# A change to a kernel

A Trainium2 kernel in raw Bass. Each change is traced through the code before it is run; then its result is given, and at the end why.

## The inputs

From the reference program:

~~~python
kernel_name = 'mk_audio_tower_d2_tok_audfeat1024_r4_049f2f'
~~~

The reference program's inputs, by name, type and shape:

~~~text
x: float32 [8, 750, 256]
L0_attn_Wq: float32 [16, 256]
L0_attn_bq: float32 [16]
L0_attn_Wk: float32 [16, 256]
L0_attn_bk: float32 [16]
L0_attn_Wv: float32 [16, 256]
L0_attn_bv: float32 [16]
L0_ffn_w_gate: float32 [704, 256]
L0_ffn_w_up: float32 [704, 256]
L0_ffn_w_down: float32 [256, 704]
L1_attn_attn_circuit_params: float32 [16, 16]
L1_attn_ffn_circuit_params: float32 [16]
L1_attn_w1: float32 [1024, 16]
L1_attn_b1: float32 [1024]
L1_attn_w2: float32 [256, 1024]
L1_attn_b2: float32 [256]
L1_attn_gamma1: float32 [256]
L1_attn_beta1: float32 [256]
L1_attn_gamma2: float32 [256]
L1_attn_beta2: float32 [256]
L1_ffn_Wg: float32 [8, 256]
L1_ffn_routing_bias: float32 [8]
L1_ffn_W1: float32 [8, 682, 256]
L1_ffn_W2: float32 [8, 682, 256]
L1_ffn_W3: float32 [8, 256, 682]
L1_ffn_Ws1: float32 [682, 256]
L1_ffn_Ws2: float32 [682, 256]
L1_ffn_Ws3: float32 [256, 682]
~~~

## The kernel

This version passes the check below. Parts that the changes do not touch are left out, as marked.

~~~python
from contextlib import ExitStack
import concourse.bass as bass
from concourse import mybir
F32 = mybir.dt.float32
F32R = mybir.dt.float32r
I32 = mybir.dt.int32
ALU = mybir.AluOpType
ACT = mybir.ActivationFunctionType
AX = mybir.AxisListType
P = 128
D = 256
KD = D // P
TILES = 24
CT = 4
CHUNKS = TILES // CT
CW = CT * P
TOK = TILES * P
HD = 16
KS = 66
FI = 704
FK = 6
# ... lines 22 to 27 stand in the diff
HID = 682
HK = 6
HT = HID - (HK - 1) * P
LOW = P // 2
# ... lines 32 to 39 left out
ARENA = TILES * D + 2 * KD * TOK + 4 * (W12 + W3) + 2 * HK * CW + W12 + W3 + SCRATCH
# ... lines 41 to 45 left out
class Order:
    def __init__(self, eng, sem):
        self.eng, self.sem, self.total, self.base, self.k = eng, sem, 0, 0, 0
    def enter(self, i, per):
        self.base, self.per, self.k = self.total + i * per, per, 0
    def leave(self, rounds):
        assert self.k == self.per, (self.k, self.per)
        self.total += rounds * self.per
        self.base, self.k = self.total, 0
    def step(self, ins, alone=None):
        self.k += 1
        ins.then_inc(self.sem, 1)
        self.eng.wait_ge(self.sem, self.base + self.k)
        if alone is not None:
            self.eng.sem_inc(alone, 1)
    def settle(self):
        self.total += self.k
        self.base, self.k = self.total, 0
def tower(nc, x_rows, x_cols, wqkv, bqkv, w_gu, w_dn, cos_w1, cos_w2, vecs, wg, rbias,
          ident_in, before_in, e_w12, e_w3, out):
    ctx = ExitStack()
    with ctx:
# ... lines 68 to 72 left out
        wqkv_sb = sb("wqkv_sb", [P, KD, 3 * HD])
        bqkv_sb = sb("bqkv_sb", [P, 3 * HD])
# ... lines 75 to 77 left out
        before = sb("before", [P, EXPERTS, EXPERTS])
# ... lines 79 to 85 left out
        gates = sb("gates", [P, TILES, EXPERTS])
        weights = sb("weights", [P, TILES, EXPERTS])
        row_top = sb("row_top", [P, TILES])
# ... lines 89 to 95 left out
        U0 = H0 + TILES * D
        C0 = U0 + 2 * KD * TOK
        R0 = C0 + 2 * (2 * W12 + 2 * W3) + 2 * HK * CW
# ... lines 99 to 101 left out
        h = at("h", H0, [P, TILES, D])
        u_hi = at("u_hi", U0, [P, KD, TOK], F32R)
        u_lo = at("u_lo", U0 + KD * TOK, [P, KD, TOK], F32R)
        kT = at("kT", U0, [P, TOK], F32R)
        qT = at("qT", U0 + TOK, [P, TOK], F32R)
        o = C0
        def nxt(name, shape, dt=F32):
            nonlocal o
            n = 1
            for s in shape[1:]:
                n *= s
            t = at(name, o, shape, dt)
            o += -(-n // 8) * 8
            return t
        xT = [nxt(f"xT{i}", [P, KD, CW]) for i in range(2)]
# ... lines 117 to 119 left out
        ln1T = nxt("ln1T", [P, KD, CW])
        qkv = nxt("qkv", [P, CT, 3 * HD])
        kq_pack = nxt("kq_pack", [P, 2, CT, 3 * HD])
        seg_max = nxt("seg_max", [P, CT])
# ... lines 124 to 133 stand in the diff
        wq_e = nxt("wq_e", [P, 4 * D])
        wq_t = nxt("wq_t", [P, 4 * D])
        wq_s = nxt("wq_s", [P, 3, 64])
        assert o <= R0
        raw_ffn = at("raw_ffn", R0, [P, 11 * D + 2 * FI])
# ... lines 139 to 141 left out
        wgu = [nxt(f"wgu_{x}", [P, KD, 2 * FI], F32R) for x in ("hi", "lo")]
# ... lines 143 to 145 left out
        xqT = [nxt(f"xqT_{x}", [P, KD, CW], F32R) for x in ("hi", "lo")]
        hqT = [nxt(f"hqT_{x}", [P, FK, P], F32R) for x in ("hi", "lo")]
        rT = [nxt(f"rT_{x}", [P, FT, 2 * P], F32R) for x in ("hi", "lo")]
        qcT = nxt("qcT", [P, CW], F32R)
# ... lines 150 to 163 left out
        f_t = nxt("f_t", [P, FI])
        g_t = nxt("g_t", [P, FI])
# ... lines 166 to 175 left out
        hid = [nxt(f"hid_{x}", [P, HK, CW], F32R) for x in ("hi", "lo")]
        assert o == R0
        o = S0
        act_t = nxt("act_t", [P, 2, CW])
        prod_t = nxt("prod_t", [P, 2, CW])
        gate_rel = nxt("gate_rel", [P, TILES, EXPERTS])
        gate_exp = nxt("gate_exp", [P, TILES, EXPERTS])
        assert o <= END
        o = R0 - 2 * HK * CW
        beats = nxt("beats", [P, TILES, EXPERTS, EXPERTS])
        ties = nxt("ties", [P, TILES, EXPERTS, EXPERTS])
        ps = ctx.enter_context(nc.psum_tensor("ps", [P, 8, 512], F32))
        psf = ps[:, :, :].rearrange("p b n -> p (b n)")
        names = """consts_loaded xT0_loaded xT1_loaded rows0_loaded rows1_loaded ffn_loaded w12c_loaded
# ... lines 190 to 196 stand in the diff
        qc_ready qcT_ps qcT_ready rel_ps rel_hi rel_lo w2_ready w2_used
        u_ready uT_ps uT_f32 uT_hi gate_ps gate_used gate_rel_ready gate_exp_ready weights_ready
        w_hi w_split h12_ready silu_done pair_free hid_hi hid_ready acc_ready acc_used""".split()
        names += [f"{what}_{kind}" for kind in NORMS for what in ("var", "rstd")]
        s = {n: sem(n) for n in names}
        block = ctx.enter_context(nc.Block())
        def stage_end(eng, n):
            eng.drain().then_inc(s["stage_done"], 1)
            eng.wait_ge(s["stage_done"], 5 * n)
        def wait_alone(eng, sem, value):
            eng.wait_ge(sem, value)
            eng.sem_inc(s["waited"], 1)
# ... lines 209 to 212 left out
        def segments(eng, scores, step):
            scores(0, 0)
            step(0, 0, True, False, True)
            with eng.Fori(0, CHUNKS // 2 - 1) as k:
                step(2 * k + 1, 1, True, True, True)
# ... lines 218 to 223 stand in the diff
            with eng.Fori(2, CHUNKS) as i:
                step(i, True, True, True)
            step(CHUNKS, False, True, True)
            step(CHUNKS + 1, False, False, True)
# ... lines 228 to 232 left out
        def each_expert(eng, body):
            body(0, 0, True)
            with eng.Fori(0, EXPERTS // 2 - 1) as i:
# ... lines 236 to 248 left out
        def _(sp):
# ... lines 250 to 253 left out
            def load_chunk(c, u):
                sp.dma_start(xT[u][:, :, :], x_cols[bass.ds(c, 1)].rearrange("a p k t -> p (a k) t")).then_inc(s[f"xT{u}_loaded"], 16)
                sp.dma_start(h[:, bass.ds(c * CT, CT), :],
                             x_rows[bass.ds(c, 1)].rearrange("a p t d -> p (a t) d")).then_inc(s[f"rows{u}_loaded"], 16)
            load_chunk(0, 0)
            load_chunk(1, 1)
            with sp.Fori(1, CHUNKS // 2) as i:
                for u in range(2):
                    wait_alone(sp, s[f"rows{u}_loaded"], 16 * i)
                    wait_alone(sp, s["scores_ready"], 2 * i)
                    load_chunk(2 * i + u, u)
            sp.dma_start(raw_ffn[:, 0:11 * D], w_gu).then_inc(s["ffn_loaded"], 16)
            sp.dma_start(raw_ffn[:, 11 * D:], w_dn).then_inc(s["ffn_loaded"], 16)
# ... lines 267 to 273 stand in the diff
                sp.dma_start(raw_w3[:, :, :], e_w3[bass.ds(e, 1)].rearrange("a p k n -> p (a k) n")).then_inc(s["raw_loaded"], 16)
            load_expert(0)
            with sp.Fori(1, EXPERTS + 1) as e:
                sp.wait_ge(s["w_split"], e * CHUNKS)
                load_expert(e)
            with sp.Fori(0, CHUNKS) as c:
                sp.wait_ge(s["acc_used"], (EXPERTS * CHUNKS + 1 + c) * CT + 1)
                sp.dma_start(out[bass.ds(c, 1)].rearrange("a p t d -> p (a t) d"),
                             h[:, bass.ds(c * CT, CT), :]).then_inc(s["stored"], 16)
            sp.wait_ge(s["stored"], 16 * CHUNKS)
        @block.gpsimd
        def _(pool):
            nc.gpsimd.memset(neg_half[:, :], -0.5).then_inc(s["neg_half_ready"], 1)
            pool.wait_ge(s["neg_half_ready"], 1)
# ... lines 288 to 294 stand in the diff
                    if not there:
                        continue
                    nm = norms[kind]
                    pool.wait_ge(s["var_" + kind], c + 1)
                    ins = nc.gpsimd.tensor_tensor(nm["rstd"][:, :], nm["var_eps"][:, :], neg_half[:, :], ALU.pow)
                    if kind in ACT_NORMS:
                        ins.then_inc(s["pool_order"], 1)
                        pool.wait_ge(s["pool_order"], shifts_before(i, kind) + 1)
                        ins = nc.gpsimd.tensor_tensor(shift[kind][:, :], neg_mean[kind][:, :], nm["rstd"][:, :], ALU.mult)
                    ins.then_inc(s["rstd_" + kind], 1)
            def shifts_before(i, kind):
                if kind == "y1":
# ... lines 307 to 313 stand in the diff
            act.sem_inc(s["packsT_ready"], 1)
            act.wait_ge(s["packs_zeroed"], 1)
            def segment_scores(i, u):
                act.wait_ge(s["negmax_ready"], i + 1)
                for t in range(CT):
                    ins = A(p_seg[:, t, :], ps[:, 0, t * P:(t + 1) * P], ACT.Exp, bias=seg_max[:, t:t + 1],
                            scale=1.0 / 16, accum_out=seg_sum[:, t:t + 1])
                ins.then_inc(s["probs_ready"], 1)
            def segment_step(i, u, att, proj, ahead):
                if att:
                    act.wait_ge(s["probsT_ps"], i + 1)
                    A(pT_seg[:, :, :].rearrange("p a b -> p (a b)"), ps[:, 1, :], ACT.Copy).then_inc(s["probsT_ready"], 1)
                if proj:
                    c = i - 1
                    act.wait_ge(s["lnT_ps"], c + 1)
                    A(ln1T[:, :, :], ps[:, 4:6, :], ACT.Copy).then_inc(s["lnT_ready"], 1)
                if ahead:
                    segment_scores(i + 1, 1 - u)
                if proj:
                    act.wait_ge(s["packsT_ps"], c + 1)
                    A(kT[0:48, bass.ds(c * CW, CW)], ps[0:48, 7, :], ACT.Copy)
# ... lines 335 to 360 stand in the diff
                A(hi, src, ACT.Copy).then_inc(s["wT_hi"], 1)
            act.wait_ge(s["w12c_loaded"], 64)
            act.wait_ge(s["w1p_zeroed"], 1)
            for g, rows in ((0, HD + 1), (1, HD + 1), (2, HD)):
                A(w1p[32 * g:32 * g + rows, :], raw_w1[32 * g:32 * g + rows, :], ACT.Copy)
            A(w2s[0][:, :, :], raw_w2[:, :, :], ACT.Copy).then_inc(s["w12c_hi"], 1)
            def ffn_steps(c):
                def silu(t):
                    act.wait_ge(s["gu_ready"], CT * c + t + 1)
                    A(g_t[:, :], psf[:, 1024:1024 + FI], ACT.Silu).then_inc(s["silu_ready"], 1)
                def hidden_hi(t):
                    act.wait_ge(s["hqT_ps"], CT * c + t + 1)
                    A(hqT[0][:, :, :], psf[:, 0:FK * P].rearrange("p (k n) -> p k n", k=FK), ACT.Copy).then_inc(s["hqT_hi"], 1)
                return silu, hidden_hi
            def circuit_steps(c):
                def cosine(j):
                    d = t_c[:, :, :] if j == 0 else t_c[:, :, 0:HD]
                    act.wait_ge(s["red_ready"], 2 * c + j + 1)
                    A(d, d, ACT.Abs).then_inc(s["act_order"], 1)
                    act.wait_ge(s["act_order"], 2 * c + j + 1)
                    A(d, d, ACT.Sin, bias=half_pi[:, :], scale=-1.0).then_inc(s["cos_ready"], 1)
                def relu(j):
                    act.wait_ge(s["rel_ps"], FT * c + j + 1)
                    f = 2 * (j % 4)
                    A(rT[0][:, f:f + 2, :].rearrange("p f n -> p (f n)"), ps[:, 5 + j % 2, :], ACT.Relu).then_inc(s["rel_hi"], 1)
                return cosine, relu
            def normalise(kind, dst, c):
                act.wait_ge(s["rstd_" + kind], c + 1)
                for t in range(CT):
                    ins = A(dst[:, t, :], h[:, bass.ds(c * CT + t, 1), :].rearrange("p a d -> p (a d)"), ACT.Identity,
                            bias=shift[kind][:, t:t + 1], scale=norms[kind]["rstd"][:, t:t + 1])
                return ins
            def step(i, X, Y, Z):
                silu, hidden_hi = ffn_steps(i)
                cosine, relu = circuit_steps(i - 1)
                y, z = i - 1, i - 2
                if Y:
                    normalise("y1", t_a, y).then_inc(s["y1_normed"], 1)
                if X:
                    act.wait_ge(s["xqT_ps"], i + 1)
                    A(xqT[0][:, :, :], ps[:, 0:2, :], ACT.Copy).then_inc(s["xqT_hi"], 1)
                if Y:
                    if Z:
                        act.wait_ge(s["tc_free"], z + 1)
                    act.wait_ge(s["y1_normed"], y + 1)
                    A(t_c[:, :, :], t_a[:, :, :], ACT.Identity, bias=to_round[:, 0:1], scale=INV_TWO_PI).then_inc(s["turns_ready"], 1)
                    act.wait_ge(s["turns_ready"], 2 * y + 1)
                    A(t_c[:, :, :], t_c[:, :, :], ACT.Identity, bias=to_round[:, 1:2]).then_inc(s["turns_ready"], 1)
                if X:
                    silu(0)
                if Z:
                    normalise("z2", x1, z).then_inc(s["u_ready"], 1)
                if Y:
                    cosine(0)
                if Z:
                    act.wait_ge(s["uT_ps"], z + 1)
                    A(xa[:, :, :].rearrange("p a b -> p (a b)"), psf[:, 5 * 512:7 * 512], ACT.Copy).then_inc(s["uT_f32"], 1)
                    A(u_hi[:, :, bass.ds(z * CW, CW)], ps[:, 5:7, :], ACT.Copy).then_inc(s["uT_hi"], 1)
                if X:
                    silu(1)
                    hidden_hi(0)
                if Y:
                    cosine(1)
                if Y:
                    act.wait_ge(s["qcT_ps"], i)
                    A(qcT[0:QC, :], ps[0:QC, 5, :], ACT.Copy).then_inc(s["qcT_ready"], 1)
                for t in range(3):
                    if Y:
                        relu(2 * t)
                        relu(2 * t + 1)
                    if X:
                        if t < 2:
                            silu(t + 2)
                        hidden_hi(t + 1)
                if Y:
# ... lines 436 to 442 stand in the diff
                for dst, src, w in PARTS(u, 0):
                    ins = A(dst[:, bass.ds(c * w, w)], src[:, bass.ds(c * w, w)], ACT.Copy)
                ins.then_inc(s["w_hi"], 1)
            def expert(x, u, then_split):
                with act.Fori(0, CHUNKS) as c:
                    m = x * CHUNKS + c
                    for k in range(HK):
# ... lines 450 to 453 left out
                        A(act_t[0:r, k % 2, :], ps[0:r, 2 * (k % 2), :], ACT.Silu).then_inc(s["silu_done"], 1)
# ... lines 455 to 460 left out
            with act.Fori(0, CHUNKS) as c:
# ... lines 462 to 464 left out
        def _(dve):
            V = nc.vector
            od = Order(dve, s["dve_order"])
            V.memset(kT[0:96, :].bitcast(F32), 0.0)
            V.memset(qT[0:96, :].bitcast(F32), 0.0)
# ... lines 470 to 472 left out
            od.step(V.memset(v1[:, :, HD:HD + 1], 1.0))
            V.memset(kT[64:66, :].bitcast(F32), 1.0).then_inc(s["packs_zeroed"], 1)
            od.settle()
            for name in ("o_used", "gu_used", "acc_used"):
                dve.sem_inc(s[name], 1)
            dve.wait_ge(s["consts_loaded"], 16 * 7)
            def norm_stats(kind, src, var_sem):
# ... lines 480 to 482 left out
                od.step(ins, s["waited"])
# ... lines 484 to 489 left out
            def normalise(kind, dst, src, rstd_sem, n):
                nm = norms[kind]
                dve.wait_ge(s[rstd_sem], n)
                for t in range(CT):
                    ins = V.tensor_scalar(dst(t), src(t), nm["mv"][:, t, 0:1], nm["rstd"][:, t:t + 1], ALU.subtract, ALU.mult)
                return ins
            def segment_scores(i, u):
                dve.wait_ge(s["scores_ready"], i + 1)
                od.step(V.reduce_max(seg_rec[:, :], ps[:, 0, :].rearrange("p (a b) -> p a b", a=CT), AX.X))
                V.tensor_scalar(seg_max[:, :], seg_rec[:, :], -1.0 / 16, None, ALU.mult).then_inc(s["negmax_ready"], 1)
            def segment_step(i, u, att, proj, ahead):
                if proj:
                    c = i - 1
                    hp = h[:, bass.ds(c * CT, CT), :]
                    norm_stats("x", lambda t: hp[:, t, :], "var_ready")
                    normalise("x", lambda t: ln1[:, t, :], lambda t: hp[:, t, :], "rstd_ready", c + 1).then_inc(s["ln_ready"], 1)
                if att:
                    dve.wait_ge(s["attn_ready"], i + 1)
                    od.step(V.reciprocal(seg_rec[:, :], seg_sum[:, :]))
                    for t in range(CT):
                        hv = h[:, bass.ds(i * CT + t, 1), :].rearrange("p a d -> p (a d)")
                        ins = V.tensor_scalar(hv, psf[:, 1024 + t * D:1024 + (t + 1) * D], seg_rec[:, t:t + 1], None, ALU.mult)
                    od.step(ins, s["waited"])
                if ahead:
                    segment_scores(i + 1, 1 - u)
                if proj:
                    dve.wait_ge(s["qkv_ready"], c + 1)
                    od.step(V.tensor_tensor(qkv[:, :, :], ps[:, 6, 0:CT * 48].rearrange("p (t n) -> p t n", t=CT),
                                            bqkv_sb[:, :].unsqueeze(1).to_broadcast([P, CT, 48]), ALU.add))
                    q, k = qkv[:, :, 0:HD], qkv[:, :, HD:2 * HD]
                    qp, kp = kq_pack[:, 0], kq_pack[:, 1]
                    V.tensor_copy(qp[:, :, 0:HD].bitcast(F32R), q)
                    V.tensor_copy(kp[:, :, 0:HD].bitcast(F32R), k)
                    V.tensor_copy(qp[:, :, HD:2 * HD].bitcast(F32R), q)
                    V.tensor_copy(v1[:, bass.ds(c * CT, CT), 0:HD], qkv[:, :, 2 * HD:3 * HD])
                    od.step(V.tensor_copy(kp[:, :, 2 * HD:3 * HD].bitcast(F32R), k))
                    V.tensor_tensor(qp[:, :, 2 * HD:3 * HD], q, qp[:, :, 0:HD], ALU.subtract)
                    V.tensor_tensor(kp[:, :, HD:2 * HD], k, kp[:, :, 0:HD], ALU.subtract).then_inc(s["packs_ready"], 1)
            segment_scores(0, 0)
            segment_step(0, 0, True, False, True)
            od.settle()
            with dve.Fori(0, CHUNKS // 2 - 1) as k:
                od.enter(k, 2 * 7)
                segment_step(2 * k + 1, 1, True, True, True)
                segment_step(2 * k + 2, 0, True, True, True)
            od.leave(CHUNKS // 2 - 1)
            segment_step(CHUNKS - 1, 1, True, True, False)
# ... lines 537 to 553 stand in the diff
                wide = lambda t: t.unsqueeze(2).to_broadcast([P, nb, BLK])
                eng_od.step(V.tensor_reduce(am, v(src), AX.X, ALU.max, apply_absolute_value=True))
                V.tensor_scalar(scl, am, 1.0 / 6, 1e-12, ALU.mult, ALU.max)
                eng_od.step(V.tensor_scalar(rec, am, (1.0 + 2.0 ** -22) / 6, 1e-12, ALU.mult, ALU.max))
                eng_od.step(V.reciprocal(am, rec))
                eng_od.step(V.tensor_tensor(v(dst), v(src), wide(am), ALU.mult))
                eng_od.step(V.tensor_scalar(e.bitcast(I32), dst.bitcast(I32), 0x7F800000, None, ALU.bitwise_and))
                eng_od.step(V.tensor_scalar(cc, e, 1.0, 1.5 * 2.0 ** 22, ALU.max, ALU.mult))
# ... lines 562 to 585 stand in the diff
                hi, lo, src = WT(g)
                V.tensor_tensor(lo, src, hi.bitcast(F32), ALU.subtract).then_inc(s["wT_free"], 1)
            dve.wait_ge(s["w12c_hi"], 1)
            od.step(V.memset(qc_pack[:, :, :], 0.0))
            V.memset(qc_pack[:, :, HD:HD + 1], 1.0)
            V.memset(qc_pack[:, :, 32 + HD:33 + HD], 1.0)
            V.tensor_tensor(w2s[1][:, :, :], raw_w2[:, :, :], w2s[0][:, :, :].bitcast(F32), ALU.subtract)
# ... lines 593 to 596 left out
            V.tensor_tensor(b2p[32:33, :], vec_sb[32:33, 4, :], b2p[32:33, :].bitcast(F32), ALU.subtract)
            od.step(V.tensor_tensor(w1p[32:33 + HD, :], raw_w1[32:33 + HD, :], w1p[32:33 + HD, :].bitcast(F32), ALU.subtract))
            od.settle()
            flat = lambda t: t[:, :, :].rearrange("p a b -> p (a b)")
            tiles = lambda b: lambda t: b[:, t, :]
            def ffn_steps(c):
                def product(t):
                    n = CT * c + t
                    dve.wait_ge(s["silu_ready"], n + 1)
                    V.tensor_tensor(f_t[:, :], g_t[:, :], psf[:, 1024 + FI:1024 + 2 * FI], ALU.mult).then_inc(s["gu_used"], 1)
                    dve.wait_ge(s["gu_used"], n + 2)
                    quantise(f_t[:, :], f_t[:, :], flat(xe)[:, 0:FI], flat(xc)[:, 0:FI], q_s, FI // BLK, od).then_inc(s["hq_ready"], 1)
                def hidden_lo(t):
# ... lines 610 to 612 left out
                    V.tensor_tensor(hqT[1][:, :, :], psf[:, 0:FK * P].rearrange("p (k n) -> p k n", k=FK),
                                    hqT[0][:, :, :].bitcast(F32), ALU.subtract).then_inc(s["hqT_ready"], 1)
                return product, hidden_lo
            def add_down(c, t):
                wait_alone(dve, s["dn_ready"], CT * c + t + 1)
                hv = h[:, bass.ds(c * CT + t, 1), :].rearrange("p a d -> p (a d)")
                return V.tensor_tensor(hv, psf[:, 768:1024], hv, ALU.add)
# ... lines 620 to 632 left out
            def affine_norm(kind, dst, src, gamma, beta, c, read_sem=None):
                nm = norms[kind]
                dve.wait_ge(s["rstd_" + kind], c + 1)
                for t in range(CT):
                    ins = V.scalar_tensor_tensor(dst[:, t, :], src[:, t, :], nm["mv"][:, t, 0:1], vec_sb[:, gamma, :], ALU.subtract, ALU.mult)
# ... lines 638 to 645 left out
            def step(i, X, Y, Z):
# ... lines 647 to 651 left out
                if Y:
                    od.step(add_down(y, CT - 1), s["waited"])
                    norm_stats("y1", tiles(hy), "var_y1")
                if X:
                    od.step(normalise("x", tiles(xa), tiles(hx), "rstd_x", i + 1))
                    quantise(flat(xa), flat(xa), flat(xe), flat(xc), q_s, 64, od).then_inc(s["xq_ready"], 1)
# ... lines 658 to 661 left out
                if X:
                    dve.wait_ge(s["xqT_hi"], i + 1)
                    V.tensor_tensor(xqT[1][:, :, :], ps[:, 0:2, :], xqT[0][:, :, :].bitcast(F32), ALU.subtract).then_inc(s["xqT_ready"], 1)
                if Z:
                    od.step(affine_norm("z1", x1, t_c, 2, 3, z, "tc_free"))
                    od.step(V.tensor_tensor(hz, hz, x1[:, :, :], ALU.add), s["waited"])
# ... lines 668 to 671 left out
                if X:
                    product(0)
                if Y:
                    running_products(t_c[:, :, :].rearrange("p t (g d) -> p (t g) d", d=HD), y, 0)
                    od.step(V.tensor_tensor(t_c[:, :, :], t_c[:, :, :], t_a[:, :, :], ALU.add))
                    norm_stats("y2", tiles(t_c), "var_y2")
                if Z:
                    dve.wait_ge(s["uT_hi"], z + 1)
                    cols = bass.ds(z * CW, CW)
                    V.tensor_tensor(u_lo[:, :, cols], flat(xa).rearrange("p (k n) -> p k n", k=KD), u_hi[:, :, cols].bitcast(F32), ALU.subtract)
                cs = t_c[:, :, 0:HD]
                if Y:
                    od.step(affine_norm("y2", x1, t_c, 0, 1, y))
                    od.step(V.tensor_scalar(cs, x1[:, :, 0:HD], INV_TWO_PI, ROUND, ALU.mult, ALU.add))
                    od.step(V.tensor_scalar(cs, cs, ROUND, None, ALU.subtract))
                    less_turns(cs, cs, x1[:, :, 0:HD], t_b[:, :, 0:HD])
                if X:
                    hidden_lo(0)
                if Z:
                    dve.wait_ge(s["gate_ps"], z + 1)
                    V.tensor_tensor(gates[:, bass.ds(z * CT, CT), :], ps[:, 7, 0:CT * EXPERTS].rearrange("p (t e) -> p t e", t=CT),
                                    rb_sb[:, :].unsqueeze(1).to_broadcast([P, CT, EXPERTS]), ALU.add).then_inc(s["gate_used"], 1)
                if Y:
                    running_products(cs, y, 1)
                    V.tensor_copy(qc_pack[:, :, 0:HD].bitcast(F32R), cs)
                    od.step(V.tensor_copy(qc_pack[:, :, 32:32 + HD].bitcast(F32R), cs))
                    V.tensor_tensor(qc_pack[:, :, 64:64 + HD], cs, qc_pack[:, :, 0:HD], ALU.subtract).then_inc(s["qc_ready"], 1)
                def relu_lo(j):
# ... lines 700 to 702 left out
                    V.scalar_tensor_tensor(lo, ps[:, 5 + j % 2, :], 0.0, hi.bitcast(F32), ALU.max, ALU.subtract).then_inc(s["rel_lo"], 1)
                for t in range(3):
                    if X:
# ... lines 706 to 712 left out
                    if X:
# ... lines 714 to 719 left out
            od.settle()
            with dve.Fori(2, CHUNKS) as i:
                od.enter(i - 2, 71)
                step(i, True, True, True)
            od.leave(CHUNKS - 2)
# ... lines 725 to 731 stand in the diff
                            ALU.subtract).then_inc(s["gate_rel_ready"], 1)
            all4 = [P, TILES, EXPERTS, EXPERTS]
            g_j = gates[:, :, :].unsqueeze(2).to_broadcast(all4)
            g_e = gates[:, :, :].unsqueeze(3).to_broadcast(all4)
            V.tensor_tensor(beats[:, :, :, :], g_j, g_e, ALU.is_gt)
            od.step(V.tensor_tensor(ties[:, :, :, :], g_j, g_e, ALU.is_equal))
            od.step(V.tensor_tensor(ties[:, :, :, :], ties[:, :, :, :], before[:, :, :].unsqueeze(1).to_broadcast(all4), ALU.mult))
            od.step(V.tensor_tensor(beats[:, :, :, :], beats[:, :, :, :], ties[:, :, :, :], ALU.add))
            od.step(V.reduce_sum(weights[:, :, :], beats[:, :, :, :], AX.X))
# ... lines 741 to 743 left out
            od.step(V.reduce_sum(row_top[:, :], weights[:, :, :], AX.X))
            od.step(V.reciprocal(row_top[:, :], row_top[:, :]))
            V.tensor_tensor(weights[:, :, :], weights[:, :, :], row_top[:, :].unsqueeze(2).to_broadcast([P, TILES, EXPERTS]),
                            ALU.mult).then_inc(s["weights_ready"], 1)
            dve.wait_ge(s["weights_ready"], 1)
            def split_lo(u, c):
                for (dst, src, w), (hi, _, _) in zip(PARTS(u, 1), PARTS(u, 0)):
                    part = bass.ds(c * w, w)
                    ins = V.tensor_tensor(dst[:, part], src[:, part], hi[:, part].bitcast(F32), ALU.subtract)
                ins.then_inc(s["w_split"], 1)
            def expert(x, u, then_split):
                with dve.Fori(0, CHUNKS) as c:
                    m = x * CHUNKS + c
                    for k in range(HK):
# ... lines 758 to 767 left out
                        V.tensor_tensor(lo, prod_t[0:r, k % 2, :], hid[0][0:r, k, :].bitcast(F32), ALU.subtract).then_inc(s["hid_ready"], 1)
# ... lines 769 to 772 left out
                    for t in range(CT):
                        hv = h[:, bass.ds(c * CT + t, 1), :].rearrange("p a d -> p (a d)")
                        if isinstance(x, int) and x == 0:
                            ins = V.tensor_tensor(hv, ps[:, 4 + t, 0:D], hv, ALU.add)
                        else:
                            w = weights[:, bass.ds(c * CT + t, 1), bass.ds(x - 1, 1)].rearrange("p a e -> p (a e)")
                            ins = V.scalar_tensor_tensor(hv, ps[:, 4 + t, 0:D], w, hv, ALU.mult, ALU.add)
                        ins.then_inc(s["acc_used"], 1)
            with dve.Fori(0, CHUNKS) as c:
# ... lines 782 to 785 left out
        def _(pe):
            M = nc.tensor.matmul
            def T(outp, in_, rows=P):
                return nc.tensor.transpose(outp, in_, ident[0:rows, 0:rows])
            pe.wait_ge(s["consts_loaded"], 16 * 7)
            pe.sem_inc(s["p_used"], 2)
            def segment_scores(i, u):
# ... lines 793 to 795 left out
                for t in range(CT):
                    for k in range(KD):
                        x = xT[u][:, k, t * P:(t + 1) * P]
                        ins = M(ps[:, 0, t * P:(t + 1) * P], x, x, start=k == 0, stop=k == KD - 1)
                ins.then_inc(s["scores_ready"], 1)
            def segment_step(i, u, att, proj, ahead):
                c = i - 1
                if att:
                    pe.wait_ge(s["probs_ready"], i + 1)
                    for t in range(CT):
                        ins = T(ps[:, 1, t * P:(t + 1) * P], p_seg[:, t, :])
                    ins.then_inc(s["probsT_ps"], 1)
                    pe.wait_ge(s["probsT_ready"], i + 1)
                    for t in range(CT):
                        ins = M(psf[:, 1024 + t * D:1024 + (t + 1) * D], pT_seg[:, t, :],
                                h[:, bass.ds(i * CT + t, 1), :].rearrange("p a d -> p (a d)"), start=True, stop=True)
                    ins.then_inc(s["attn_ready"], 1)
                if proj:
                    pe.wait_ge(s["ln_ready"], c + 1)
                    for k in range(KD):
                        for t in range(CT):
                            ins = T(ps[:, 4 + k, t * P:(t + 1) * P], ln1[:, t, k * P:(k + 1) * P])
                    ins.then_inc(s["lnT_ps"], 1)
                if ahead:
                    segment_scores(i + 1, 1 - u)
                if proj:
                    pe.wait_ge(s["lnT_ready"], c + 1)
                    pe.wait_ge(s["packsT_ready"], c + 1)
                    for t in range(CT):
                        for k in range(KD):
                            ins = M(ps[:, 6, t * 48:(t + 1) * 48], ln1T[:, k, t * P:(t + 1) * P], wqkv_sb[:, k, :],
# ... lines 827 to 829 left out
                    for t in range(CT):
                        T(ps[0:48, 7, t * P:(t + 1) * P], kq_pack[:, 1, t, :])
                        ins = T(ps[0:48, 6, t * P:(t + 1) * P], kq_pack[:, 0, t, :])
# ... lines 833 to 876 stand in the diff
                if g < 6:
                    k, j0 = g // 3, 4 * (g % 3)
                    for j in range(j0, min(j0 + 4, 11)):
                        ins = T(ps[:, g % 4, (j - j0) * P:(j - j0 + 1) * P], raw_ffn[:, j * D + k * P:j * D + (k + 1) * P])
                else:
                    for a in range(2):
                        k = 2 * (g - 6) + a
                        r = min(P, FI - k * P)
                        for n in range(2):
                            c0 = 11 * D + n * FI + k * P
                            ins = T(ps[0:r, g % 4, a * D + n * P:a * D + (n + 1) * P], raw_ffn[:, c0:c0 + r])
                ins.then_inc(s["wT_ps"], 1)
            pe.wait_ge(s["wT_free"], 9)
            def ffn_steps(c):
                def gate_up(t):
                    tt = slice(t * P, (t + 1) * P)
                    pe.wait_ge(s["gu_used"], CT * c + t + 1)
                    for b in range(3):
                        w = min(512, 2 * FI - 512 * b)
# ... lines 896 to 900 left out
                def hidden(t):
                    pe.wait_ge(s["hq_ready"], CT * c + t + 1)
                    for k in range(FK):
                        r = min(P, FI - k * P)
                        ins = T(psf[0:r, k * P:(k + 1) * P], f_t[:, k * P:k * P + r])
                    ins.then_inc(s["hqT_ps"], 1)
                def down(t):
                    pe.wait_ge(s["hqT_ready"], CT * c + t + 1)
                    for k in range(FK):
                        r = min(P, FI - k * P)
                        ins = mm3(psf[:, 768:1024], hqT[0][0:r, k, :], hqT[1][0:r, k, :], wdn[0][0:r, k, :], wdn[1][0:r, k, :],
# ... lines 912 to 914 left out
            def circuit_steps(c):
                def rel(j):
                    if j >= 2:
                        pe.wait_ge(s["rel_lo"], FT * c + j - 1)
                    for a in range(2):
                        f = 2 * (j % 4) + a
                        ins = M(ps[:, 5 + j % 2, a * 256:(a + 1) * 256], w1p[0:QC, f * P:(f + 1) * P],
                                qcT[0:QC, (j // 4) * 256:(j // 4 + 1) * 256], start=True, stop=True)
                    ins.then_inc(s["rel_ps"], 1)
                def w2(hf):
# ... lines 925 to 927 left out
                    elif not isinstance(c, int) or c > 0:
                        pe.wait_ge(s["gate_used"], c)
                    for t in range(2):
# ... lines 931 to 933 left out
                        ins = M(ps[:, 7, t * D:(t + 1) * D], ones2[0:64, :], b2p[0:64, :], start=False, stop=True)
                    ins.then_inc(s["w2_ready"], 1)
                return rel, w2
            def step(i, X, Y, Z):
# ... lines 938 to 940 left out
                if X:
                    pe.wait_ge(s["xq_ready"], i + 1)
                    for k in range(KD):
                        for t in range(CT):
                            ins = T(ps[:, k, t * P:(t + 1) * P], xa[:, t, k * P:(k + 1) * P])
                    ins.then_inc(s["xqT_ps"], 1)
                if X:
                    pe.wait_ge(s["xqT_ready"], i + 1)
                    gate_up(0)
                if Z:
                    pe.wait_ge(s["u_ready"], z + 1)
                    for k in range(KD):
                        for t in range(CT):
                            ins = T(ps[:, 5 + k, t * P:(t + 1) * P], x1[:, t, k * P:(k + 1) * P])
                    ins.then_inc(s["uT_ps"], 1)
                if X:
                    gate_up(1)
                if Z:
                    pe.wait_ge(s["uT_f32"], z + 1)
                    uTc = xa[:, :, :].rearrange("p a b -> p (a b)").rearrange("p (k n) -> p k n", k=KD)
                    for t in range(CT):
                        for k in range(KD):
                            ins = M(ps[:, 7, t * EXPERTS:(t + 1) * EXPERTS], uTc[:, k, t * P:(t + 1) * P], wg_sb[:, k, :],
                                    start=k == 0, stop=k == KD - 1)
                    ins.then_inc(s["gate_ps"], 1)
                if X:
                    hidden(0)
                if Y:
# ... lines 969 to 971 left out
                    for t in range(CT):
                        ins = T(ps[0:QC, 5, t * P:(t + 1) * P], qc_pack[:, t, :])
# ... lines 974 to 977 left out
                if X:
# ... lines 979 to 984 left out
                if X:
# ... lines 986 to 992 left out
                if X:
# ... lines 994 to 997 left out
                    rel(7)
                if X:
                    down(3)
# ... lines 1001 to 1007 stand in the diff
                with pe.Fori(0, CHUNKS) as c:
                    m = x * CHUNKS + c
                    cols = bass.ds(c * CW, CW)
# ... lines 1011 to 1020 left out
                    for k in range(HK):
                        pe.wait_ge(s["hid_ready"], m * HK + k + 1)
                        for t in range(CT):
# ... lines 1024 to 1027 left out
                            else:
                                M(ps[:, 4 + t, 0:D], hid[0][:, k, tt], w["w3"][0][:, k, :], start=False, stop=False)
                                ins = M(ps[:, 4 + t, 0:D], hid[0][0:LOW, k, tt], w["w3"][1][0:LOW, k, :],
# ... lines 1031 to 1033 left out
def kernel(**inputs):
# ... lines 1035 to 1040 left out
    B, S, _ = f("x").shape
# ... lines 1042 to 1046 left out
    cols = c(x.reshape(CHUNKS, CW, KD, P).transpose(0, 3, 2, 1))
# ... lines 1048 to 1051 left out
    def expert(w1, w2, w3):
        w12 = np.zeros((D, W12_COLS), np.float32)
        tail = 2 * FULL
        w12[:, :FULL], w12[:, FULL:tail] = w1[:FULL].T, w2[:FULL].T
        w12[:, tail:tail + HT], w12[:, tail + LOW:tail + LOW + HT] = w1[FULL:].T, w2[FULL:].T
        wo = np.zeros((HK * P, D), np.float32)
        wo[:HID] = w3.T
        wo[FULL + LOW:FULL + LOW + HT] = w3.T[FULL:]
# ... lines 1060 to 1062 left out
    wqkv = np.concatenate([f("L0_attn_Wq"), f("L0_attn_Wk"), f("L0_attn_Wv")]).T
# ... lines 1064 to 1083 left out
~~~

## The check

Each version is built for the chip and then run in the instruction-level simulator with its race detector on. The run must end, and the outputs must be finite and agree with the reference within bounds. A version can fail by a data race, a semaphore race, a deadlock, NaN or inf, wrong values, a read of memory that it has not written, or a refusal by the build. The simulator fills memory that was never written with NaN and refuses most reads of bytes that still belong to an earlier tile.

## Change 1, to the kernel above

~~~diff
--- before.py
+++ after.py
@@ -22,6 +22,8 @@
 BLK = 16
 NF = 1024
 FT = NF // P
+NJ = TILES // 2
+MAXG = 8
 QC = 2 * 32 + HD
 EXPERTS = 8
 TOPK = 4
@@ -124,10 +126,10 @@
         seg_sum = nxt("seg_sum", [P, CT])
         seg_rec = nxt("seg_rec", [P, CT])
         v1 = nxt("v1", [P, TILES, HD + 1])
-        q_st = [nxt(f"q_st{i}", [P, P], F32R) for i in range(2)]
-        row_max = nxt("row_max", [P, TILES, 2])
-        neg_max = nxt("neg_max", [P, TILES])
-        neg_max2 = nxt("neg_max2", [P, TILES, 2])
+        q_st = nxt("q_st", [P, CW], F32R)
+        row_max = nxt("row_max", [P, CT, CHUNKS])
+        neg_max = nxt("neg_max", [P, CT])
+        neg_max2 = nxt("neg_max2", [P, CT, 2])
         probs = nxt("probs", [P, 2, 2, CW])
         oT = nxt("oT", [P, CW])
         att_rec = nxt("att_rec", [P, CT])
@@ -190,7 +192,7 @@
         raw_loaded stored dve_order act_order stage_done waited neg_half_ready packs_zeroed
         scores_ready negmax_ready probs_ready probsT_ps probsT_ready attn_ready var_ready
         rstd_ready ln_ready lnT_ps lnT_ready qkv_ready packs_ready packsT_ps packsT_ready
-        qst_ready max_scores max_free negmax2_ready negT_ps
+        qst_ready max_scores max_free negmax2_ready negT_ps qmax_ready
         st_ready p_ready p_used oT_ready o_ps o_used
         w1p_zeroed wT_ps wT_hi wT_free w12c_hi xq_ready xqT_ps xqT_hi xqT_ready gu_ready silu_ready gu_used
         hq_ready hqT_ps hqT_hi hqT_ready dn_ready pool_order tc_free turns_ready y1_normed red_ready cos_ready
@@ -218,6 +220,12 @@
                 step(2 * k + 2, 0, True, True, True)
             step(CHUNKS - 1, 1, True, True, False)
             step(CHUNKS, 0, False, True, False)
+        def attention(eng, step):
+            step(0, False, True, True)
+            with eng.Fori(1, CHUNKS - 2) as c:
+                step(c, True, True, True)
+            step(CHUNKS - 2, True, True, False)
+            step(CHUNKS - 1, True, False, False)
         def pipeline(eng, step):
             step(0, True, False, False)
             step(1, True, True, False)
@@ -267,7 +275,7 @@
             for g, rows in ((0, HD + 1), (1, HD + 1), (2, HD)):
                 sp.dma_start(raw_w1[32 * g:32 * g + rows, :], cos_w1[0:rows, :]).then_inc(s["w12c_loaded"], 16)
             sp.dma_start(raw_w2[:, :, :], cos_w2).then_inc(s["w12c_loaded"], 16)
-            for n in (1, 2, 3, 4):
+            for n in (1, 2, 3):
                 stage_end(sp, n)
             def load_expert(e):
                 sp.dma_start(raw_w12[:, :, :], e_w12[bass.ds(e, 1)].rearrange("a p k n -> p (a k) n")).then_inc(s["raw_loaded"], 16)
@@ -288,7 +296,7 @@
             with pool.Fori(0, CHUNKS) as c:
                 pool.wait_ge(s["var_ready"], c + 1)
                 nc.gpsimd.tensor_tensor(norms["x"]["rstd"][:, :], norms["x"]["var_eps"][:, :], neg_half[:, :], ALU.pow).then_inc(s["rstd_ready"], 1)
-            for n in (1, 2, 3):
+            for n in (1, 2):
                 stage_end(pool, n)
             def step(i, X, Y, Z):
                 for kind, there, c in (("x", X, i), ("y1", Y, i - 1), ("z1", Z, i - 2), ("z2", Z, i - 2), ("y2", Y, i - 1)):
@@ -307,7 +315,7 @@
                     return 0 if isinstance(i, int) and i == 1 else 2 * i - 3
                 return 2 * CHUNKS - 1 if isinstance(i, int) and i == CHUNKS + 1 else 2 * i - 2
             pipeline(pool, step)
-            stage_end(pool, 4)
+            stage_end(pool, 3)
         @block.scalar
         def _(act):
             A = nc.scalar.activation
@@ -335,26 +343,31 @@
                     A(qT[0:48, bass.ds(c * CW, CW)], ps[0:48, 6, :], ACT.Copy).then_inc(s["packsT_ready"], 1)
             segments(act, segment_scores, segment_step)
             stage_end(act, 1)
-            def place_query(t, u):
-                A(q_st[u][0:48, :], qT[0:48, bass.ds(t * P, P)].bitcast(F32), ACT.Copy).then_inc(s["qst_ready"], 1)
-            place_query(0, 0)
-            place_query(1, 1)
-            with act.Fori(1, TILES // 2) as i:
-                for u in range(2):
-                    act.wait_ge(s["max_scores"], 2 * (2 * i + u) - 2)
-                    place_query(2 * i + u, u)
-            act.wait_ge(s["negT_ps"], 1)
-            A(qT[64:66, :], psf[0:2, 0:TOK], ACT.Copy)
-            stage_end(act, 2)
-            with act.Fori(0, CHUNKS) as c:
-                for j in range(TILES // 2):
-                    n = c * (TILES // 2) + j
+            def place_queries(c):
+                A(q_st[0:48, :], qT[0:48, bass.ds(c * CW, CW)].bitcast(F32), ACT.Copy).then_inc(s["qst_ready"], 1)
+            def copy_maxima(c):
+                act.wait_ge(s["negT_ps"], c + 1)
+                A(qT[64:66, bass.ds(c * CW, CW)], ps[0:2, 5, :], ACT.Copy).then_inc(s["qmax_ready"], 1)
+            def attend(c, prev, ahead, place):
+                for j in range(NJ):
+                    n = c * NJ + j
                     act.wait_ge(s["st_ready"], n + 1)
                     act.wait_ge(s["p_used"], n + 1)
                     A(probs[:, j % 2, :, :], ps[:, 2 * (j % 2):2 * (j % 2) + 2, :], ACT.Exp, scale=1.0 / 16).then_inc(s["p_ready"], 1)
-                act.wait_ge(s["p_used"], (c + 1) * (TILES // 2) + 2)
-                A(oT[0:17, :], ps[0:17, 4, :], ACT.Copy).then_inc(s["oT_ready"], 1)
-            stage_end(act, 3)
+                    if j == 0 and prev:
+                        act.wait_ge(s["p_used"], n + 2)
+                        A(oT[0:17, :], ps[0:17, 4, :], ACT.Copy).then_inc(s["oT_ready"], 1)
+                    if j == NJ - 2 and ahead:
+                        copy_maxima(c + 1)
+                        if place:
+                            place_queries(c + 2)
+            place_queries(0)
+            copy_maxima(0)
+            place_queries(1)
+            attention(act, attend)
+            act.wait_ge(s["p_used"], CHUNKS * NJ + 2)
+            A(oT[0:17, :], ps[0:17, 4, :], ACT.Copy).then_inc(s["oT_ready"], 1)
+            stage_end(act, 2)
             for g in range(9):
                 act.wait_ge(s["wT_ps"], g + 1)
                 hi, _, src = WT(g)
@@ -436,7 +449,7 @@
                     relu(6)
                     relu(7)
             pipeline(act, step)
-            stage_end(act, 4)
+            stage_end(act, 3)
             act.wait_ge(s["gate_rel_ready"], 1)
             A(gate_exp[:, :, :], gate_rel[:, :, :], ACT.Exp).then_inc(s["gate_exp_ready"], 1)
             def split_hi(x, u, c):
@@ -537,17 +550,6 @@
             segment_step(CHUNKS, 0, False, True, False)
             od.settle()
             stage_end(dve, 1)
-            dve.sem_inc(s["max_free"], 2)
-            with dve.Fori(0, TILES) as t:
-                for g in range(2):
-                    dve.wait_ge(s["max_scores"], 2 * t + g + 1)
-                    V.reduce_max(row_max[:, bass.ds(t, 1), g:g + 1], psf[:, g * 1536:(g + 1) * 1536].unsqueeze(1), AX.X).then_inc(s["max_free"], 1)
-            dve.wait_ge(s["max_free"], 2 * TILES + 2)
-            od.step(V.tensor_reduce(neg_max[:, :], row_max[:, :, :], AX.X, ALU.max, negate=True))
-            od.step(V.tensor_copy(neg_max2[:, :, 0:1].bitcast(F32R), neg_max[:, :].unsqueeze(2)))
-            V.tensor_tensor(neg_max2[:, :, 1:2], neg_max[:, :].unsqueeze(2), neg_max2[:, :, 0:1], ALU.subtract).then_inc(s["negmax2_ready"], 1)
-            od.settle()
-            stage_end(dve, 2)
             def quantise(dst, src, e, cc, sc, nb, eng_od):
                 v = lambda t: t.rearrange("p (b k) -> p b k", k=BLK)
                 am, scl, rec = sc[:, 0, 0:nb], sc[:, 1, 0:nb], sc[:, 2, 0:nb]
@@ -562,24 +564,52 @@
                 eng_od.step(V.tensor_tensor(e, dst, cc, ALU.add))
                 eng_od.step(V.tensor_tensor(e, e, cc, ALU.subtract))
                 return V.tensor_tensor(v(dst), v(e), wide(scl), ALU.mult)
-            dve.wait_ge(s["ffn_loaded"], 32)
-            for a, b in ((0, 1024), (1024, 2048), (2048, 2816), (2816, 3520), (3520, 4224)):
-                n = b - a
-                od.step(quantise(raw_ffn[:, a:b], raw_ffn[:, a:b], wq_e[:, 0:n], wq_t[:, 0:n], wq_s, n // BLK, od))
-            od.settle()
-            with dve.Fori(0, CHUNKS) as c:
-                od.enter(c, 1)
+            dve.sem_inc(s["max_free"], 2)
+            def maxima(c, g):
+                for n in range(3 * g, 3 * g + 3):
+                    t, kc = n // CHUNKS, n % CHUNKS
+                    dve.wait_ge(s["max_scores"], c * 3 * MAXG + n + 1)
+                    V.reduce_max(row_max[:, t, kc:kc + 1], ps[:, 6 + n % 2, :], AX.X).then_inc(s["max_free"], 1)
+            def negate_maxima(c):
+                dve.wait_ge(s["max_free"], (c + 1) * 3 * MAXG + 2)
+                od.step(V.tensor_reduce(neg_max[:, :], row_max[:, :, :], AX.X, ALU.max, negate=True))
+                od.step(V.tensor_copy(neg_max2[:, :, 0:1].bitcast(F32R), neg_max[:, :].unsqueeze(2)))
+                V.tensor_tensor(neg_max2[:, :, 1:2], neg_max[:, :].unsqueeze(2), neg_max2[:, :, 0:1], ALU.subtract).then_inc(s["negmax2_ready"], 1)
+            def add_attention(c):
                 dve.wait_ge(s["o_ps"], c + 1)
                 o4 = ps[:, 5, 0:CT * 17].rearrange("p (t n) -> p t n", t=CT)
                 od.step(V.reciprocal(att_rec[:, :].unsqueeze(2), o4[:, :, HD:HD + 1]))
-                hc = h[:, bass.ds(c * CT, CT), :]
                 for t in range(CT):
-                    hv = hc[:, t, :].rearrange("p (g d) -> p g d", d=HD)
+                    hv = h[:, bass.ds(c * CT + t, 1), :].rearrange("p a (g d) -> p (a g) d", d=HD)
                     ins = V.scalar_tensor_tensor(hv, o4[:, t, 0:HD].unsqueeze(1).to_broadcast([P, HD, HD]),
                                                  att_rec[:, t:t + 1], hv, ALU.mult, ALU.add)
                 ins.then_inc(s["o_used"], 1)
-            od.leave(CHUNKS)
-            stage_end(dve, 3)
+            def attend(c, prev, ahead, place):
+                if ahead:
+                    maxima(c + 1, 0)
+                if prev:
+                    add_attention(c - 1)
+                if ahead:
+                    for g in range(1, MAXG):
+                        maxima(c + 1, g)
+                    negate_maxima(c + 1)
+                part = raw_ffn[:, bass.ds(c * FI, FI)]
+                od.step(quantise(part, part, wq_e[:, 0:FI], wq_t[:, 0:FI], wq_s, FI // BLK, od), s["waited"])
+            for g in range(MAXG):
+                maxima(0, g)
+            negate_maxima(0)
+            dve.wait_ge(s["ffn_loaded"], 32)
+            attend(0, False, True, True)
+            od.settle()
+            with dve.Fori(1, CHUNKS - 2) as c:
+                od.enter(c - 1, 12)
+                attend(c, True, True, True)
+            od.leave(CHUNKS - 3)
+            attend(CHUNKS - 2, True, True, False)
+            attend(CHUNKS - 1, True, False, False)
+            add_attention(CHUNKS - 1)
+            od.settle()
+            stage_end(dve, 2)
             V.memset(w1p[0:96, :].bitcast(F32), 0.0).then_inc(s["w1p_zeroed"], 1)
             for g in range(9):
                 dve.wait_ge(s["wT_hi"], g + 1)
@@ -725,7 +755,7 @@
             step(CHUNKS, False, True, True)
             step(CHUNKS + 1, False, False, True)
             od.settle()
-            stage_end(dve, 4)
+            stage_end(dve, 3)
             dve.sem_inc(s["pair_free"], 2)
             od.step(V.reduce_max(row_top[:, :], gates[:, :, :], AX.X))
             V.tensor_tensor(gate_rel[:, :, :], gates[:, :, :], row_top[:, :].unsqueeze(2).to_broadcast([P, TILES, EXPERTS]),
@@ -833,44 +863,57 @@
                     ins.then_inc(s["packsT_ps"], 1)
             segments(pe, segment_scores, segment_step)
             stage_end(pe, 1)
-            with pe.Fori(0, TILES // 2) as i:
-                for u in range(2):
-                    t = 2 * i + u
-                    pe.wait_ge(s["qst_ready"], t + 1)
-                    for g in range(2):
-                        pe.wait_ge(s["max_free"], 2 * t + g + 1)
-                        for j in range(3):
-                            ins = M(ps[:, 3 * g + j, :], q_st[u][0:48, :], kT[0:48, (3 * g + j) * CW:(3 * g + j + 1) * CW],
-                                    start=True, stop=True)
-                        ins.then_inc(s["max_scores"], 1)
-            pe.wait_ge(s["negmax2_ready"], 1)
-            for t in range(TILES):
-                ins = T(psf[0:2, t * P:(t + 1) * P], neg_max2[:, t, :])
-            ins.then_inc(s["negT_ps"], 1)
-            stage_end(pe, 2)
-            with pe.Fori(0, CHUNKS) as c:
-                NJ = TILES // 2
-                def scores(j):
-                    for a in range(2):
-                        kt = 2 * j + a
-                        ins = M(ps[:, 2 * (j % 2) + a, :], kT[0:KS, kt * P:(kt + 1) * P],
-                                qT[0:KS, bass.ds(c * CW, CW)], start=True, stop=True)
-                    ins.then_inc(s["st_ready"], 1)
-                scores(0)
+            def maxima(c, g):
+                for n in range(3 * g, 3 * g + 3):
+                    t, kc = n // CHUNKS, n % CHUNKS
+                    pe.wait_ge(s["max_free"], c * 3 * MAXG + n + 1)
+                    M(ps[:, 6 + n % 2, :], q_st[0:48, t * P:(t + 1) * P], kT[0:48, kc * CW:(kc + 1) * CW],
+                      start=True, stop=True).then_inc(s["max_scores"], 1)
+            def transpose_maxima(c):
+                pe.wait_ge(s["negmax2_ready"], c + 1)
+                for t in range(CT):
+                    ins = T(ps[0:2, 5, t * P:(t + 1) * P], neg_max2[:, t, :])
+                ins.then_inc(s["negT_ps"], 1)
+            def scores(c, j):
+                for a in range(2):
+                    kt = 2 * j + a
+                    ins = M(ps[:, 2 * (j % 2) + a, :], kT[0:KS, kt * P:(kt + 1) * P],
+                            qT[0:KS, bass.ds(c * CW, CW)], start=True, stop=True)
+                ins.then_inc(s["st_ready"], 1)
+            def transpose_output(c):
+                wait_alone(pe, s["oT_ready"], c + 1)
+                for t in range(CT):
+                    ins = T(ps[:, 5, t * 17:(t + 1) * 17], oT[0:17, t * P:(t + 1) * P], 17)
+                ins.then_inc(s["o_ps"], 1)
+            def attend(c, prev, ahead, place):
+                if ahead:
+                    pe.wait_ge(s["qst_ready"], c + 2)
                 for j in range(NJ):
-                    if j + 1 < NJ:
-                        scores(j + 1)
+                    if j < NJ - 1:
+                        scores(c, j + 1)
+                    elif ahead:
+                        pe.wait_ge(s["qmax_ready"], c + 2)
+                        scores(c + 1, 0)
+                    if j < MAXG and ahead:
+                        maxima(c + 1, j)
+                    if j == MAXG + 1 and ahead:
+                        transpose_maxima(c + 1)
+                    if j == 0 and prev:
+                        transpose_output(c - 1)
                     pe.wait_ge(s["p_ready"], c * NJ + j + 1)
                     for a in range(2):
                         kt = 2 * j + a
                         ins = M(ps[0:17, 4, :], v1[:, kt, :], probs[:, j % 2, a, :], start=kt == 0, stop=kt == TILES - 1)
                     ins.then_inc(s["p_used"], 1)
-                pe.wait_ge(s["o_used"], c + 1)
-                wait_alone(pe, s["oT_ready"], c + 1)
-                for t in range(CT):
-                    ins = T(ps[:, 5, t * 17:(t + 1) * 17], oT[0:17, t * P:(t + 1) * P], 17)
-                ins.then_inc(s["o_ps"], 1)
-            stage_end(pe, 3)
+            pe.wait_ge(s["qst_ready"], 1)
+            for g in range(MAXG):
+                maxima(0, g)
+            transpose_maxima(0)
+            pe.wait_ge(s["qmax_ready"], 1)
+            scores(0, 0)
+            attention(pe, attend)
+            transpose_output(CHUNKS - 1)
+            stage_end(pe, 2)
             for g in range(9):
                 if g >= 4:
                     pe.wait_ge(s["wT_free"], g - 3)
@@ -1001,7 +1044,7 @@
                 if Y:
                     w2(1)
             pipeline(pe, step)
-            stage_end(pe, 4)
+            stage_end(pe, 3)
             def expert(x, u, then_split):
                 w = slot[u]
                 wait_alone(pe, s["w_split"], (x + 1) * CHUNKS)
~~~

### Trace

1. Inventory, in diff order.
   - Constants NJ = 12 and MAXG = 8.
   - q_st becomes one [P, 512] buffer. row_max is [P, 4, 6], neg_max [P, 4] and neg_max2 [P, 4, 2].
   - New semaphore qmax_ready, and a new `attention` driver with steps c = 0, 1..3, 4, 5.
   - SP stage list 1..3; Pool stages 1, 2, then 3.
   - ACT: place_queries, copy_maxima (reads bank 5, writes qT rows 64:66) and attend.
   - DVE: the separate maxima stage is removed. New maxima (banks 6 and 7), negate_maxima, add_attention (bank 5) and attend, with weight quantisation by FI slices.
   - PE: maxima, transpose_maxima (bank 5), scores (banks 0-3), PV (bank 4) and transpose_output (bank 5). `pe.wait_ge(s["o_used"], c + 1)` is removed.
   - Final stages are renumbered from 4 to 3.

2. Stage counts. Each of SP, Pool, ACT, DVE and PE now calls stage_end with 1, 2, 3, so the thresholds 5, 10, 15 each have five contributors. The numbering is consistent.

3. Do the weight slices cover the same data? raw_ffn has 11*256 + 2*704 = 4224 columns, and 6*704 = 4224. 704 = 44*16, so no block is cut; wq_e holds 1024 and wq_s holds 64. ffn_loaded is awaited at 32 before the first slice. Covered exactly.

4. Does `od.enter(c - 1, 12)` match? quantise has 8 steps: reduce, rec, reciprocal, mult, and, cc, add, subtract. Its outer step makes 9. add_attention adds 1 and negate_maxima 2, total 12. Three trips are left with CHUNKS - 3 = 3. Exact.

5. Maxima handshake. For c = 0, PE needs max_free >= n+1 and starts with 2, so matmul n = 2 needs 3, meaning reduce 0 is done; banks 6 and 7 alternate properly. For c = 3 the base is 72; before n = 0 the frees total at least 73 once reduce 70 is done. Last: c = 5, n = 23 needs 144, which is 142 reduces, so n = 21 is done. row_max index t = n//6, kc = n%6 fills 4 by 6 entries before negate_maxima, which waits 24(c+1)+2. Sound.

6. q_st reuse. Chunk 0 is placed first. place_queries(1) follows copy_maxima(0), which waits negT_ps 1; those transposes follow all maxima(0) matmuls on PE. The Trainium skill (TensorE page) states that MATMULs complete in program order, so q_st is no longer being read. The same chain holds at c = 3, where chunk 5 is placed; c = 4 places nothing. PE waits qst_ready c+2. neg_max2 is rewritten only after max_scores from the next chunk, again issued after the transposes. Closed.

7. Who writes qT[64:66] before scores? copy_maxima(c+1) runs after exp j = 10 and PE waits qmax_ready c+2 before scores(c+1, 0). At the start, PE waits 1. Chunks 0..5 are all produced. Columns of different chunks are disjoint, so a write to c+1 does not touch scores of c.

8. Banks 0-3 and probs. scores(c, 1) writes banks 2 and 3 after PE waited p_ready for j = 11 of c-1; scores(c+1, 0) writes banks 0 and 1 after p_ready of j = 10. NJ is even, so parity carries across chunks. exp n waits p_used n+1, two of which are preset, so PV n-2 is done. Safe.

9. Bank 4 and oT. For c = 1, ACT after exp 12 waits p_used 14, meaning 12 PVs, then copies bank 4. PE's PV with start=True for c = 1, j = 0 comes after transpose_output(0), which waits oT_ready 1. The last copy waits 72 + 2. Ordered both ways.

10. Can the engines deadlock? At c = 1, j = 0, PE issues scores(1, 1), maxima(2, 0), then waits oT_ready 1. DVE serves maxima(2, 0) before waiting on o_ps 1, and ACT's exp 12 needs scores(1, 0), already issued. At j = 9, PE waits negmax2_ready after all eight groups. ACT's exp 10 comes before its negT_ps wait, and PE issued scores 10 at j = 9 before transpose_maxima. No cycle at c = 0, 1 or 4; c = 5 drops the lookahead.

11. Is bank 5 protected now that the o_used wait is gone? Its writers are `T(ps[0:2, 5, ...], neg_max2...)` and `T(ps[:, 5, t * 17:...], oT...)`.
    - At c = 1: transpose_output(0), then DVE add_attention(0), then negate_maxima(2). PE waits negmax2_ready 3 before writing bank 5 at j = 9. DVE is strict FIFO per the Trainium skill (TensorE page), and od steps lie between, so the reads are done.
    - ACT copies bank 5 and increments qmax_ready; PE waits 3 at j = 11, then writes transpose_output(1) at c = 2. Ordered.
    - At c = 4, the chain through negmax2_ready 6 and qmax_ready 6 covers add_attention(3) before transpose_output(4).

12. The last trip has `ahead` False. At c = 5, j = 0 PE writes ps[:, 5, 0:68] in transpose_output(4) and raises o_ps to 5. DVE then runs add_attention(4), reading bank 5 by a reciprocal and four scalar_tensor_tensor operations. PE goes on with scores and PVs for j = 1..11. There is no transpose_maxima and no qmax_ready wait, because both stand under `ahead`. Then it calls transpose_output(5).

13. Does any other wait order add_attention(4) before that call? PE waits only p_ready 61..72 and then oT_ready 6. ACT's increments for these depend on st_ready and p_used, both from PE. `wait_alone` only increments "waited" after its own wait. DVE does increment o_used, but neither transpose_output nor the last attend waits on it. DVE could still be in quantise of slice 4 while PE and ACT complete chunk 5 by themselves. So PE may write the same 68 columns of bank 5 that DVE reads. The Trainium skill (PSUM page) adds that a TensorE write and a VectorE read in one bank and quadrant at once raise a collision. The removed wait was the ordering edge, and only this final pair lacks a substitute.

14. Remaining spots. q_st grows by 256 floats while row_max, neg_max and neg_max2 shrink; growth is small. No operand moves to Pool or DMA. The tail's h writes and o_ps counts (6 in all) match.

15. Forecast: counts, slices and lookahead hold. The fault is the unordered pair on bank 5, DVE add_attention(4) reading against PE transpose_output(5) writing. Actual overlap depends on timing, but the missing order exists on every run, so a data race should be reported before any value check.

Verdict before the run: it fails with a data race (chance of passing: 14 in 100).

### Result

The version failed with a data race.

~~~text
PsumBankConflict: PSUM bank conflict (core 0): PE WRITE(ps) and the earlier DVE READ(ps) both use PSUM bank 5, partitions 0-31, and nothing orders them: the earlier instruction is DVE instruction #412 and engine PE is only synchronized with DVE instructions through #397.
Prior Instruction I-2078 : DVE TensorScalarPtr out=[dt.float32@h_49_set+4864:[[6144, 128], [1, 256]]] in=[dt.float32@ps_set+2611:[[4096, 128], [0, 16], [1, 16]], dt.float32@att_rec_72_set+3:[[4, 128], [1, 1]], dt.float32@h_49_set+4864:[[6144, 128], [1, 256]]] op0=AluOpType.mult reverse0=False op1=AluOpType.add reverse1=False apply_transpose=False is_tensor_scalar_addr=False is_scalar_tensor_tensor=True is_tensor_tensor_scan=False negate_second_output=False  update:S[o_used]++1
Current Instruction I-4968 :  PE Matmult out=[dt.float32@ps_set+2560:[[4096, 128], [1, 17]]] in=[dt.float32@ident_set:[[128, 17], [1, 17]], dt.float32@oT_71_set:[[512, 17], [1, 128]]] start_tensor_calc=True stop_tensor_calc=True is_transpose=True tile_size=(32, 128) tile_position=(0, 0) 
~~~

## Trying a fix

Step 13 found it: I-2078, offset 4864 = 19*256 of `h`, is tile 3 of add_attention(4), DVE #412; I-4968 is transpose_output(5), with PE synchronized only through #397. PE must wait for `o_used` 6: one preset plus five chunks.

~~~diff
--- before.py
+++ after.py
@@ -913,4 +913,5 @@
             scores(0, 0)
             attention(pe, attend)
+            pe.wait_ge(s["o_used"], CHUNKS)
             transpose_output(CHUNKS - 1)
             stage_end(pe, 2)
~~~

The count reaches 6 only when add_attention(4) has finished reading bank 5. That call needs `o_ps` 5, already raised at c = 5, so no cycle arises. The seventh increment needs `o_ps` 6, which follows the new wait. Earlier bank 5 writes keep their chain through `negmax2_ready`. No order count or space changes; the remaining risk is a fault in the later stages or in the values that the race hid. Chance of passing: 88 in 100.

The patched version passed the check.

The run confirms that one wait before the last `transpose_output` cures the fault and that no further failure stood behind it in this check; the patched version was not run on a chip. It gives up only the unordered overlap of that call with `add_attention(4)`, and the lookahead stays whole. The same wait with `c + 1` inside `transpose_output` is another place to mend.

## Why change 1 failed

The Trainium skill's PSUM page gives the rule: two engines must not touch one bank and quadrant at the same time, so a semaphore has to order them. Before the change, `pe.wait_ge(s["o_used"], c + 1)` stood ahead of every chunk's output transposes. A chip would be exposed too: if DVE lags, PE overwrites unread sums, and overlap in time raises `PSUM_COLLISION`; such an overlap was not run.

The trace in hindsight. The forecast was right. Steps 12 and 13 decided it, and both hold. Recounted and holding as well: 12 order steps per trip, `max_free` 73 and 144, `p_used` 14 and 74, `p_ready` 61 to 72, 4224 = 6*704 columns. Step 11's chain for earlier chunks fits the code. The patched version keeps the rest and passes, which agrees with the trace on deadlock, `q_st` reuse and the probs banks, for the check only.

To carry over. When a software pipeline drops a direct buffer-free wait because lookahead work orders the engines indirectly, trace the final trips, where the lookahead is switched off, and name the wait that still orders each reuse of the bank.
